# Transformer block with modulated rotary attention and a top-two expert feed-forward

A Trainium2 kernel in raw Bass, and a series of changes to it. Each change is traced through the code, then its result is given.

Each compute engine runs one instruction stream: a pipelined loop over the 128 batch-and-head pairs of the attention, then a loop over 39 blocks of 128 routed rows in `all_blocks`. While batch n is in the heads, the `LATE` pieces of batch n - 1 add the attention result, normalise, route every token and scatter its rows into `xrows`; the last batch's pieces run between the first blocks. The vector engine builds `btab`, which names each block's expert and first row, in two parts: the first `EARLY` blocks from whole blocks already counted, the rest after the last batch. Act fetches the rows of a block with `get`, the tensor engine multiplies, and Pool scatters the results. Counting semaphores order everything, and inside the table each `link` increments `bt` and waits for it.

## The inputs

The reference program's inputs, by name, type and shape:

~~~text
L0_attn_x: float32 [8, 256, 256]
L0_attn_w_qkv: float32 [6144, 256]
L0_attn_w_out: float32 [256, 2048]
L0_ffn_gate_w: float32 [8, 256]
L0_ffn_w1: float32 [8, 512, 256]
L0_ffn_w2: float32 [8, 256, 512]
L0_ffn_w3: float32 [8, 512, 256]
L0_c: float32 [8, 256]
L0_wmod: float32 [256, 1536]
~~~

## The kernel

This version passes the check below. Parts that the changes do not touch are left out, as marked.

~~~python
from contextlib import ExitStack
import concourse.bass as bass
from concourse import mybir
F32 = mybir.dt.float32
F16 = mybir.dt.float16
I32 = mybir.dt.int32
ALU = mybir.AluOpType
ACT = mybir.ActivationFunctionType
AX = mybir.AxisListType
P = 128
B, S, D = 8, 256, 256
H, DH = 16, 128
E, F = 8, 512
T = B * S
NT = T // P
TT = S // P
KT = D // P
NMOD = 6
EPS = 1e-5
GATE_FLOOR = 0.25
W_UP = 64.0
V_UP = 16.0
P_UP = 256.0
O_UP = 16.0
PASSES = ((0, 0), (0, 1), (1, 0))
HQ = 4
NG = H // HQ
FT = F // P
FW = 2 * KT * F + FT * D
FPART = FW // NG
NB = 2 * T // P + E - 1
EARLY = 10
assert ((B - 1) * S * 2 - E * (P - 1)) // P >= EARLY
XS = T + P
XW = D + 2
G_UP = 16.0
FAR = 3.0e38
JITTER = 0.02
M16_AT, EXP_AT, ROUTE_OPS, TABLE_OPS = 13, 14, 26, 23
TABLE_AT = {"count": 0, "experts": 14, "first rows": 17}
CHAIN = {"first": 0, "second": 7, "both": 12, "kept": 15, "weights": 17, "rows": 22}
LATE = ["gate", "add", "statistics", "moments", "normalise", "shift", "transpose", "logits",
        "first", "second", "both", "kept", "weights", "rows", "scatter 0", "scatter 1"]
PREP = ["normalise", "transpose", "modulate", "low half"]
BETWEEN = {-2: ["gate", "add", "statistics", "moments"], -1: ["normalise"], 0: ["shift", "transpose"],
           1: ["logits", "first"], 2: ["second", "both"], 3: ["kept", "weights"],
           4: ["rows", "scatter 0"], 5: ["scatter 1", "count", "tails 0"],
           6: ["experts", "first rows", "tails 1"]}
assert [p for k in BETWEEN for p in BETWEEN[k] if p in LATE] == LATE
TABLE_STAGES = ("count", "experts", "first rows")
TABLE = 24 + E * NT + 2 * NB * E + NT + NB
YR = 2 * (T + 1)
WCOLS = H * 3 * KT * DH
WALL = WCOLS + H * D
NCH = 16
CH = WALL // NCH
ORDER = (0, 1, 2, 3, 12, 4, 5, 6, 7, 13, 8, 9, 10, 14, 11, 15)
STAGES = 3
assert len(ORDER) == NCH and WALL - WCOLS == 4 * CH and WCOLS == 12 * CH
def chunks_before(i):
    if i == -HQ:
        return range(1, STAGES)
    n = STAGES + (i + HQ - 1)
    return range(n, n + 1) if n < NCH else ()
def chunks_for(i):
    heads = min(i + 5, H)
    used = set(range(-(-heads * 3 * KT * DH // CH)))
    if i > 0:
        used |= {12 + n for n in range((i - 1) // (CH // D) + 1)}
    return 1 + max(ORDER.index(n) for n in used)
def build(nc, x, c, wmod, rope, wall, gate_w, fw, table, out, mscr, wscr, xrows, yrows):
    with ExitStack() as ctx:
        def sb(name, shape, dt=F32):
            return ctx.enter_context(nc.sbuf_tensor(name, shape, dt))
        def bank(name):
            return ctx.enter_context(nc.psum_tensor(name, [P, 512], F32))
        def sem(name):
            return ctx.enter_context(nc.semaphore(name))
        arena = sb("arena", [P, E * 2 * FW], F16)
        spans = (2 * WCOLS, 2 * B * KT * S, 2 * H * D, 2 * H * S)
        assert sum(spans) == E * 2 * FW
        cuts = [sum(spans[:i]) for i in range(5)]
        qkv16 = arena[:, cuts[0]:cuts[1]].rearrange("p (a n) -> p a n", a=2)
        hT = arena[:, cuts[1]:cuts[2]].rearrange("p (a b k s) -> p a b k s", a=2, b=B, k=KT)
# ... lines 85 to 210 left out
        block = ctx.enter_context(nc.Block())
        def batch_steps(n, step, late, prep, first=None):
            for g in range(NG):
                for j in range(HQ):
# ... lines 215 to 217 left out
                    if late:
                        late(n - 1, LATE[g * HQ + j])
                    if prep and g * HQ + j < len(PREP):
                        prep(n + 1, PREP[g * HQ + j])
        def run_heads(step, late, prep, first, eng):
            for piece in PREP:
                prep(0, piece)
            for i in range(-HQ, 0):
                first(i)
                step(i, i % HQ, 0, i, 0)
            batch_steps(0, step, None, prep, first)
            with eng.Fori(1, B - 1) as n:
                batch_steps(n, step, late, prep)
            batch_steps(B - 1, step, late, None)
            late(B - 1, "project")
        def head_out(half, h):
            return oT[:, half, h, :]
        def weights_chunk(half, n):
            if n * CH < WCOLS:
                return qkv16[:, half, n * CH:(n + 1) * CH]
            first = (n * CH - WCOLS) // D
            return wo16[:, half, first:first + CH // D, :].rearrange("p h n -> p (h n)")
        def exists(i, ahead):
            return not isinstance(i, int) or 0 <= i + ahead < B * H
        def at(i, b, h, ahead):
            if isinstance(i, int):
                return divmod(i + ahead, H)
            if h + ahead < H:
                return b, h + ahead
            return b + 1, h + ahead - H
        def wait(eng, s, value):
            if not (isinstance(value, int) and value <= 0):
                eng.wait_ge(s, value)
        def all_blocks(step, late, eng):
            for k in range(-2, 8):
                step(k, k % 2, (k - k % 2) // 2, k % 4)
                for piece in BETWEEN.get(k, ()):
                    late(B - 1, piece)
            with eng.Fori(2, (NB - 4) // 4) as r:
                for j in range(4):
                    step(r * 4 + j, j % 2, r * 2 + j // 2, j)
            for k in range((NB - 4) // 4 * 4, NB):
                step(k, k % 2, k // 2, k % 4)
        def has(k, ahead):
            return not isinstance(k, int) or 0 <= k + ahead < NB
        def zero_tails(eng, first):
            eng.wait_ge(tails, 1)
            for e in (first, first + 1):
                row = eng.value_load(free_i[0:1, e:e + 1], min_val=e * XS, max_val=e * XS + T)
                eng.dma_start(xrows[bass.ds(row, P), :], zeros[:, :]) \
                    .then_inc(tails_zero if e < E // 2 else tails_zero_too, 16)
        @block.sync
        def _(sp):
            xt = x.rearrange("(t p) n -> p t n", p=P)
            sp.dma_start(xs[:, 0:TT, :], xt[:, 0:TT, :]).then_inc(x_in, 16)
            def chunk_in(n):
                if n >= STAGES:
                    sp.wait_ge(w_lo, n + 1 - STAGES)
                sp.dma_start(stage[:, 1 + n % STAGES, :], wall[:, ORDER[n] * CH:(ORDER[n] + 1) * CH]) \
                    .then_inc(w_in[n % STAGES], 16)
            for n in range(STAGES):
# ... lines 279 to 281 left out
            chunk_in(STAGES + 1)
            sp.dma_start(stage[:, 0, 0:FPART], fw[0, :, 0:FPART]).then_inc(fw_in, 16)
            for n in range(STAGES + 2, 13):
                chunk_in(n)
# ... lines 286 to 290 left out
            def part_out(b, g):
                sp.wait_ge(fw_lo, b * NG + (g + 1))
                dst = wscr[b, :, :, g * FPART:(g + 1) * FPART] if isinstance(b, int) else \
                    wscr[bass.ds(b, 1), :, :, g * FPART:(g + 1) * FPART].squeeze(0)
                sp.dma_start(dst, split16[:, :, :]).then_inc(fw_out, 16)
            def part_in(b, g):
                src = fw[b, :, g * FPART:(g + 1) * FPART] if isinstance(b, int) else \
                    fw[bass.ds(b, 1), :, g * FPART:(g + 1) * FPART].squeeze(0)
                sp.dma_start(stage[:, 0, 0:FPART], src).then_inc(fw_in, 16)
            def next_part(b, g):
                part_out(b, g)
# ... lines 302 to 332 left out
            for j in range(2):
                sp.wait_ge(y_st[j], 16 * ((NB + 1 - j) // 2))
            results = yrows[0:YR].rearrange("(q r) n -> r q n", q=2)
            def fetch(b):
                for t in range(TT):
                    row = 1 + b * S + t * P
                    sp.dma_start(yg[:, b, :, t, :], results[row:row + P]).then_inc(yg_in[b], 16)
# ... lines 340 to 347 left out
        def _(pool):
# ... lines 349 to 352 left out
            pool.memset(ones16[:, :], 1.0).then_inc(consts, 1)
            pool.dma_start(table_sb[:, :], table).then_inc(scattered, 16)
            pool.wait_ge(consts, 5)
            pool.affine_select(out=ident[:, :], in_=ident[:, :], compare_op=ALU.not_equal, fill=1.0,
# ... lines 357 to 374 left out
            def step(i, j, b, h, g):
                if exists(i, 4):
                    k = j % 2
                    pool.wait_ge(qk_copied, i + 5)
                    pool.tensor_tensor(qkc[:, k, :], qkc[:, k, :], rope_sb[:, 0, :], ALU.mult) \
                        .then_inc(cos_done, 1)
                    pool.wait_ge(cos_done, i + 5)
                    pool.wait_ge(rot_done, i + 5)
                    pool.tensor_tensor(rot[:, k, :], qkc[:, k, :], rot[:, k, :], ALU.add) \
                        .then_inc(rope_done, 1)
                if exists(i, 2):
                    e = ex[:, (j + 2) % 2, :, :]
                    pool.wait_ge(rsummed, i + 3)
                    pool.tensor_tensor(e, e, rsum[:, (j + 2) % 2, :].unsqueeze(2).to_broadcast([P, TT, S]),
                                       ALU.mult).then_inc(normed, 1)
            def late(b, piece):
                if piece == "moments":
                    pool.wait_ge(l2_mv, (b + 1) * (TT + 1))
                    pool.tensor_tensor(rstd[:, 0:TT], mv[:, 0:TT, 1], half_neg[:, 0:TT], ALU.pow) \
                        .then_inc(l2_rstd, 1)
                if piece == "normalise":
                    pool.wait_ge(scattered, b * 64 + 16)
                    pool.wait_ge(l2_z, (b + 1) * TT)
                    pool.wait_ge(m_in, (b + 1) * 16)
                    pool.tensor_tensor(h2[:, :, 0:D], z[:, :, :], mB[:, 2:3, :].to_broadcast([P, TT, D]),
                                       ALU.mult).then_inc(h2_done, 1)
                if piece == "shift":
                    pool.wait_ge(h2_done, b * 2 + 1)
                    pool.tensor_tensor(h2[:, :, 0:D], h2[:, :, 0:D], mB[:, 3:4, :].to_broadcast([P, TT, D]),
                                       ALU.add).then_inc(h2_done, 1)
                if piece in ("tails 0", "tails 1"):
                    zero_tails(pool, 4 + 2 * int(piece[-1]))
                if piece == "scatter 0":
                    pool.wait_ge(rt, (b + 1) * ROUTE_OPS)
                    pool.tensor_tensor(held[:, 0:1], half_neg[:, 0:1], half_neg[:, 1:2], ALU.mult)
                if piece in ("scatter 0", "scatter 1"):
                    q = int(piece[-1])
                    for t in range(TT):
                        pool.indirect_dma_start(
                            xrows, bass.IndirectOffsetOnAxis(ap=slot_i[:, q, t:t + 1], axis=0),
                            h2[:, t, :], None).then_inc(scattered, 16)
            run_heads(step, late, prep, first, pool)
            def put(k, j, r, part):
                if has(k, 0):
# ... lines 419 to 423 left out
                    pool.indirect_dma_start(
                        yrows, bass.IndirectOffsetOnAxis(ap=code_i[:, j:j + 1], axis=0),
                        y_sb[:, j, :], None).then_inc(y_st[j], 16)
            all_blocks(put, late, pool)
            for b in range(B):
# ... lines 429 to 434 left out
        def _(act):
# ... lines 436 to 442 left out
            def first(i):
                if i == -HQ:
                    chunks(chunks_before(i))
            def chunks(places):
                for n in places:
                    act.wait_ge(w_in[n % STAGES], n // STAGES * 16 + 16)
                    act.activation(weights_chunk(0, ORDER[n]), stage[:, 1 + n % STAGES, :], ACT.Copy, scale=W_UP) \
                        .then_inc(w_hi, 1)
# ... lines 451 to 459 left out
            def part_high(part):
                act.wait_ge(fw_in, part * 16 + 16)
                wait(act, fw_out, part * 16)
                act.activation(split16[:, 0, :], stage[:, 0, 0:FPART], ACT.Copy, scale=W_UP) \
                    .then_inc(fw_hi, 1)
            def step(i, j, b, h, g):
                if exists(i, 2):
                    act.wait_ge(t_mm, i + 3)
                    wait(act, s_mm, i + 1)
                    act.activation(qkT[:, j % 2, 0, :], b_t[:, :], ACT.Copy).then_inc(t_hi, 1)
                if exists(i, 3):
                    act.wait_ge(v_mm, i + 4)
                    wait(act, pv_mm, i)
                    act.activation(v16[:, (j + 3) % 4, 0, :], b_v[:, 0:TT * DH], ACT.Copy,
                                   scale=V_UP / W_UP).then_inc(v_hi, 1)
                if exists(i, 4):
                    act.wait_ge(qk_mm, i + 5)
                    wait(act, rope_done, i + 3)
                    act.activation(qkc[:, j % 2, :], b_qk[:, :], ACT.Copy).then_inc(qk_copied, 1)
                if exists(i, 0):
                    act.wait_ge(pv_mm, i + 1)
                    act.activation(head_out(0, h), b_pv[:, 0:S], ACT.Copy,
                                   scale=O_UP / (P_UP * V_UP)).then_inc(o_hi, 1)
                if isinstance(i, int) and i < H:
                    chunks(chunks_before(i + 1))
                if j == 0 and exists(i, -1):
                    part_high(b * NG + g - 1)
                if exists(i, 1):
                    act.wait_ge(pt_mm, i + 2)
                    wait(act, pv_mm, i + 1)
                    act.activation(pT[:, 0, :, :], b_pt[:, :].rearrange("p (k s) -> p k s", k=KT),
                                   ACT.Copy, scale=P_UP).then_inc(pt_hi, 1)
                if exists(i, 2):
                    k = j % 2
                    act.wait_ge(maxed, i + 3)
                    wait(act, pt_mm, i + 1)
                    wait(act, rsummed, i + 1)
                    for t in range(TT):
                        e = act.activation(ex[:, k, t, :], b_s[:, t * S:(t + 1) * S], ACT.Exp,
                                           bias=nmax[:, k, t:t + 1], accum_out=esum[:, k, t:t + 1])
                    e.then_inc(exped, 1)
            def late(b, piece):
                if piece == "project":
                    part_high(B * NG - 1)
                if piece == "transpose":
                    act.wait_ge(h2_t, b + 1)
                    act.activation(h2T[:, :, :], b_ln[:, :].rearrange("p (k s) -> p k s", k=KT), ACT.Copy) \
                        .then_inc(h2_copy, 1)
                if piece in ("tails 0", "tails 1"):
                    zero_tails(act, 2 * int(piece[-1]))
                if piece == "kept":
                    act.wait_ge(rt, b * ROUTE_OPS + EXP_AT)
                    act.activation(ediff[:, :, :, :], diff[:, :, :, :], ACT.Exp).then_inc(rt_exp, 1)
            run_heads(step, late, prep, first, act)
            act.wait_ge(btab_done, 1)
            act.wait_ge(scattered, (B - 1) * 64 + 16)
            def get(k, slot):
                start = act.value_load(btab[0:1, 1, bass.ds(k, 1)], min_val=0, max_val=E * XS - P)
                act.dma_start(xg[:, slot, :], xrows[bass.ds(start, P), :]).then_inc(xg_in[slot], 16)
            get(0, 0)
            get(1, 1)
            def ffn(k, j, r, part):
                if has(k, 2):
                    act.wait_ge(xt_mm, k + 3)
                    wait(act, b_mm, k + 1)
                    act.activation(xT[:, j, 0, :, :], b_t[:, 0:D].rearrange("p (k s) -> p k s", k=KT),
                                   ACT.Copy).then_inc(x_hi, 1)
                if has(k, 4) and not (isinstance(k, int) and EARLY - 4 <= k < EARLY - 2):
                    act.wait_ge(coded, k + 3)
                    get(k + 4, j)
                if has(k, 0):
                    act.wait_ge(gt_mm, k + 1)
                    wait(act, y_mm, k)
                    act.activation(gT[:, 0, :, :], b_pt[:, :].rearrange("p (k s) -> p k s", k=FT), ACT.Copy,
# ... lines 534 to 539 left out
                if has(k, 0):
                    act.wait_ge(y_mm, k + 1)
                    wait(act, y_st[j], r * 16)
                    act.activation(y_sb[:, j, :], b_pv[:, 0:D], ACT.Copy).then_inc(y_out, 1)
                if isinstance(k, int) and k == EARLY - 3:
                    act.wait_ge(coded, EARLY)
                    act.wait_ge(btab_done, 2)
                    act.wait_ge(scattered, B * 64 + 16)
                    act.wait_ge(tails_zero, 16 * (E // 2))
                    act.wait_ge(tails_zero_too, 16 * (E - E // 2))
# ... lines 550 to 557 left out
        def _(dve):
            def low_half(out, full, scale, hi):
                return dve.scalar_tensor_tensor(out=out, in0=full, scalar=scale, in1=hi,
                                                op0=ALU.mult, op1=ALU.subtract)
            def statistics(a, b):
                before = dve_stats[0]
                for t in range(a, b):
# ... lines 565 to 568 left out
                dve.wait_ge(ln_mv, before + b - a)
                dve.tensor_scalar(mv[:, a:b, 1], mv[:, a:b, 1], EPS, None, ALU.add).then_inc(ln_mv, 1)
                dve_stats[0] += b - a + 1
            dve_stats = [0]
# ... lines 573 to 576 left out
            dve.scalar_tensor_tensor(out=c_tanh[:, :], in0=c_tanh[:, :], scalar=1.0, in1=c_sb[:, :],
                                     op0=ALU.add, op1=ALU.mult).then_inc(c_s, 1)
            dve.wait_ge(c_s, 1)
            dve.tensor_scalar(c_silu[:, :, :], c_tanh[:, :].rearrange("p (k b) -> p k b", k=KT), 0.5, None,
                              ALU.mult).then_inc(c_s, 1)
            mod_ps = b_qk[:, 0:2 * KT * B].rearrange("p (m b) -> p m b", b=B)
            def prep(b, piece):
                if piece == "normalise":
                    dve.wait_ge(ln_rstd, b + 1 if isinstance(b, int) else 3)
                    if not isinstance(b, int) or b > 0:
                        dve.wait_ge(ln_lo, b)
                    for t in range(TT):
                        tile = bass.ds(b * TT + t, 1)
                        dve.tensor_scalar(hmod[:, t, :], xs[:, tile, :].squeeze(1),
                                          mv[:, tile, 0:1].squeeze(1), rstd[:, tile],
                                          ALU.subtract, ALU.mult).then_inc(ln_z, 1)
                    if isinstance(b, int) and b == 0:
                        dve.wait_ge(mod_mm, 1)
# ... lines 595 to 599 left out
                if piece == "modulate":
                    dve.wait_ge(ln_hi, b * KT + KT)
                    for kt in range(KT):
                        dve.tensor_scalar(hmod[:, kt, :], b_ln[:, kt * S:(kt + 1) * S],
                                          modT[:, KT + kt, bass.ds(b, 1)], modT[:, kt, bass.ds(b, 1)],
                                          ALU.mult, ALU.add).then_inc(ln_mod, 1)
            def chunks(places):
                for n in places:
                    dve.wait_ge(w_hi, n + 1)
                    low_half(weights_chunk(1, ORDER[n]), stage[:, 1 + n % STAGES, :], W_UP, weights_chunk(0, ORDER[n])) \
                        .then_inc(w_lo, 1)
# ... lines 611 to 613 left out
            def first(i):
                chunks(chunks_before(i))
                if i == -2:
                    dve.wait_ge(g_mm, 1)
                    dve.tensor_scalar(m_row[:, 2, :], b_pv[0:B, 0:D], 1.0, None, ALU.add).then_inc(g_done, 1)
                    dve.tensor_copy(m_row[:, 3, :], b_pv[0:B, D:2 * D]).then_inc(g_done, 1)
                if i == -1:
# ... lines 621 to 624 left out
                if i == 0:
# ... lines 626 to 628 left out
                    dve.scalar_tensor_tensor(out=m_row[:, 0:2, :], in0=g_sign[:, :].rearrange("b (k n) -> b k n", k=2),
                                             scalar=-unit, in1=g_abs[:, :].rearrange("b (k n) -> b k n", k=2),
                                             op0=ALU.add, op1=ALU.mult).then_inc(g_done, 1)
                if i == -1:
                    dve.wait_ge(scattered, 16)
                    dve.tensor_copy(base[:, :], t_base)
                    dve.wait_ge(x_rest_in, 16)
# ... lines 636 to 639 left out
            def part_low(part):
                dve.wait_ge(fw_hi, part + 1)
                low_half(split16[:, 1, :], stage[:, 0, 0:FPART], W_UP, split16[:, 0, :]).then_inc(fw_lo, 1)
            def step(i, j, b, h, g):
                if exists(i, 2):
                    dve.wait_ge(t_hi, i + 3)
                    low_half(qkT[:, j % 2, 1, :], b_t[:, :], 1.0, qkT[:, j % 2, 0, :]).then_inc(t_lo, 1)
                if exists(i, 3):
                    k = (j + 3) % 4
                    dve.wait_ge(v_hi, i + 4)
                    low_half(v16[:, k, 1, :], b_v[:, 0:TT * DH], V_UP / W_UP, v16[:, k, 0, :]) \
                        .then_inc(v_lo, 1)
                if exists(i, 4):
                    k = j % 2
                    dve.wait_ge(qk_copied, i + 5)
                    wait(dve, t_mm, i + 3)
                    r4 = rot[:, k, :].rearrange("p (a f d) -> p a f d", a=TT * 2, f=2)
                    s4 = rope_sb[:, 1, :].rearrange("p (a f d) -> p a f d", a=TT * 2, f=2)
                    dve.tensor_tensor(r4[:, :, 0, :], qk4[:, :, 1, :], s4[:, :, 0, :], ALU.mult)
                    dve.tensor_tensor(r4[:, :, 1, :], qk4[:, :, 0, :], s4[:, :, 1, :], ALU.mult) \
                        .then_inc(rot_done, 1)
                if exists(i, 0):
                    dve.wait_ge(o_hi, i + 1)
                    low_half(head_out(1, h), b_pv[:, 0:S], O_UP / (P_UP * V_UP), head_out(0, h)) \
                        .then_inc(o_lo, 1)
                if exists(i, 2):
                    dve.wait_ge(s_mm, i + 3)
                    wait(dve, exped, i + 1)
                    dve.tensor_reduce(nmax[:, j % 2, :], b_s[:, :].rearrange("p (t s) -> p t s", t=TT),
                                      AX.X, ALU.max, negate=True).then_inc(maxed, 1)
                if exists(i, 1):
                    dve.wait_ge(pt_hi, i + 2)
                    low_half(pT[:, 1, :, :], b_pt[:, :].rearrange("p (k s) -> p k s", k=KT), P_UP,
                             pT[:, 0, :, :]).then_inc(pt_lo, 1)
                if exists(i, 2):
                    dve.wait_ge(exped, i + 3)
                    wait(dve, normed, i + 1)
                    dve.reciprocal(rsum[:, j % 2, :], esum[:, j % 2, :]).then_inc(rsummed, 1)
                if j == 0 and exists(i, -1):
                    part_low(b * NG + g - 1)
            def table(stage, early):
                steps = [TABLE_AT[stage] + (0 if early else TABLE_OPS)]
                def link(ins):
                    steps[0] += 1
                    ins.then_inc(bt, 1)
                    dve.wait_ge(bt, steps[0])
                first = 0 if early else EARLY
                n = EARLY if early else NB - EARLY
                blocks = slice(first, first + n)
                def over_blocks(v):
                    return v.unsqueeze(1).to_broadcast([P, n, E])
                if stage == "count":
                    link(dve.tensor_tensor(cnt[:, :], base[:, :], t_base, ALU.subtract))
                    ks = slice(1, NT) if early else slice(0, NT)
                    link(dve.tensor_tensor(over[:, :, ks], cnt[:, :].unsqueeze(2).to_broadcast([P, E, ks.stop - ks.start]),
                                           t_thr[:, :, ks], ALU.is_ge if early else ALU.is_gt))
                    link(dve.tensor_reduce(cnt[:, :], over[:, :, ks], AX.X, ALU.add))
                    if not early:
                        link(dve.tensor_tensor(cnt[:, :], cnt[:, :], gone[:, :], ALU.subtract))
                    link(dve.tensor_copy(ends[:, 0, :], cnt[:, :]))
                    q = 0
                    for d in (1, 2, 4):
                        link(dve.tensor_copy(ends[:, 1 - q, 0:d], ends[:, q, 0:d]))
                        link(dve.tensor_tensor(ends[:, 1 - q, d:E], ends[:, q, d:E], ends[:, q, 0:E - d], ALU.add))
                        q = 1 - q
                    assert q == 1
                    link(dve.tensor_tensor(shift[:, :], ends[:, q, :], cnt[:, :], ALU.subtract))
                    if early:
                        link(dve.tensor_scalar(gone[:, :], shift[:, :], -1.0, float(EARLY), ALU.mult, ALU.add))
                        link(dve.scalar_tensor_tensor(out=gone[:, :], in0=gone[:, :], scalar=0.0, in1=cnt[:, :],
                                                      op0=ALU.max, op1=ALU.min))
                    else:
                        link(dve.tensor_tensor(shift[:, :], shift[:, :], gone[:, :], ALU.subtract))
                    link(dve.scalar_tensor_tensor(out=shift[:, :], in0=shift[:, :], scalar=float(P), in1=t_base,
                                                  op0=ALU.mult, op1=ALU.subtract))
                if stage == "experts":
                    link(dve.tensor_tensor(bcmp[:, 0:n, :], t_blk[:, 0:n, :], over_blocks(ends[:, 1, :]), ALU.is_ge))
                    link(dve.tensor_reduce(bexp[:, 0:n], bcmp[:, 0:n, :], AX.X, ALU.add))
                    link(dve.tensor_scalar(bexp[:, 0:n], bexp[:, 0:n], E - 1.0, None, ALU.min))
                if stage == "first rows":
                    link(dve.tensor_tensor(bcmp[:, 0:n, :], t_exp[:, 0:n, :],
                                           bexp[:, 0:n].unsqueeze(2).to_broadcast([P, n, E]), ALU.is_equal))
                    link(dve.tensor_tensor(bcmp[:, 0:n, :], bcmp[:, 0:n, :], over_blocks(shift[:, :]), ALU.mult))
                    link(dve.tensor_reduce(brow[:, 0:n], bcmp[:, 0:n, :], AX.X, ALU.add))
                    link(dve.scalar_tensor_tensor(out=brow[:, 0:n], in0=t_blk[:, 0:n, 0], scalar=float(P),
                                                  in1=brow[:, 0:n], op0=ALU.mult, op1=ALU.subtract))
                    link(dve.tensor_scalar(btab[:, 1, blocks], brow[:, 0:n], base[:, E - 1:E], None, ALU.min))
                    link(dve.tensor_scalar(bfirst[:, blocks], bexp[:, 0:n], -1.0, float(E), ALU.mult, ALU.add))
                    dve.tensor_copy(btab[:, 0, blocks], bexp[:, 0:n]).then_inc(btab_done, 1)
                    assert steps[0] == (TABLE_OPS if early else 2 * TABLE_OPS)
            def late(b, piece):
                tiles = bass.ds(b * TT, TT)
                done = [CHAIN.get(piece, 0)]
                def link(ins):
                    done[0] += 1
                    ins.then_inc(rt, 1)
                    dve.wait_ge(rt, b * ROUTE_OPS + done[0])
                if piece == "project":
                    part_low(B * NG - 1)
                if piece in LATE[-3:] and isinstance(b, int) and b == B - 2:
                    table(TABLE_STAGES[LATE[-3:].index(piece)], early=True)
                if piece in TABLE_STAGES:
                    table(piece, early=False)
                if piece == "gate":
                    dve.wait_ge(o_mm, b + 1)
                    dve.wait_ge(m_in, (b + 1) * 16)
                    dve.tensor_tensor(gated[:, :, :], b_acc[:, :].rearrange("p (t n) -> p t n", t=TT),
                                      mB[:, 0:1, :].to_broadcast([P, TT, D]), ALU.mult) \
                        .then_inc(gate_done, 1)
                if piece == "add":
                    dve.wait_ge(gate_done, b + 1)
                    dve.tensor_tensor(z[:, :, :], xs[:, tiles, :], gated[:, :, :], ALU.add) \
                        .then_inc(x1_done, 1)
                if piece == "statistics":
                    dve.wait_ge(x1_done, b + 1)
                    for t in range(TT):
                        dve.bn_stats(stats[:, t, :], z[:, t, :]).then_inc(l2_stat, 1)
                if piece == "moments":
                    dve.wait_ge(l2_stat, (b + 1) * TT)
                    dve.tensor_tensor(xs[:, tiles, :], xs[:, tiles, :], gated[:, :, :], ALU.add)
                    for t in range(TT):
                        dve.bn_aggr(mv[:, t, :], stats[:, t, :]).then_inc(l2_mv, 1)
                    dve.wait_ge(l2_mv, b * (TT + 1) + TT)
                    dve.tensor_scalar(mv[:, 0:TT, 1], mv[:, 0:TT, 1], EPS, None, ALU.add).then_inc(l2_mv, 1)
                if piece == "normalise":
                    dve.wait_ge(l2_rstd, b + 1)
                    for t in range(TT):
                        dve.tensor_scalar(z[:, t, :], z[:, t, :], mv[:, t, 0:1], rstd[:, t:t + 1],
                                          ALU.subtract, ALU.mult).then_inc(l2_z, 1)
                if piece == "first":
                    dve.wait_ge(logit_mm, b + 1)
                    dve.tensor_scalar(h2[:, :, D], t_token[:, tiles], 1.0, None, ALU.mult)
                    link(dve.tensor_copy(lg[:, 0, :, :], b_ln[:, 0:TT * E].rearrange("p (t e) -> p t e", e=E)))
                if piece in ("first", "second"):
# ... lines 774 to 798 left out
                if piece == "weights":
# ... lines 800 to 807 left out
                    if isinstance(b, int) and b == B - 1:
                        dve.tensor_copy(free_i[:, :], base[:, :]).then_inc(tails, 1)
                if piece == "rows":
                    for q in range(2):
                        link(dve.tensor_tensor(srow[:, q, :, :], sel[:, q, :, :], row[:, :, :], ALU.mult))
                    link(dve.tensor_reduce(slot[:, :, :], srow[:, :, :, :], AX.X, ALU.add))
                    link(dve.tensor_scalar(slot_i[:, :, :], slot[:, :, :], 1.0, None, ALU.mult))
                    assert done[0] == ROUTE_OPS
            run_heads(step, late, prep, first, dve)
            def ffn(k, j, r, part):
                if has(k, 2):
# ... lines 819 to 822 left out
                    dve.scalar_tensor_tensor(out=spare[:, j:j + 1], in0=xg[:, j, D:D + 1], scalar=0.0,
                                             in1=t_spare[:, col], op0=ALU.is_equal, op1=ALU.mult) \
                        .then_inc(coding, 1)
                    dve.wait_ge(coding, k * 2 + 6)
                    dve.scalar_tensor_tensor(out=code[:, col], in0=code[:, col], scalar=xg[:, j, D:D + 1],
                                             in1=spare[:, j:j + 1], op0=ALU.add, op1=ALU.add) \
                        .then_inc(coded, 1)
                    dve.wait_ge(x_hi, k + 3)
                    low_half(xT[:, j, 1, :, :], b_t[:, 0:D].rearrange("p (k s) -> p k s", k=KT), 1.0,
                             xT[:, j, 0, :, :]).then_inc(x_lo, 1)
                if has(k, 0):
                    dve.wait_ge(coded, k + 1)
                    wait(dve, y_st[j], r * 16)
                    dve.tensor_scalar(code_i[:, j:j + 1], code[:, bass.ds(k, 1)], 1.0, None, ALU.mult) \
                        .then_inc(code_out, 1)
                    dve.wait_ge(g_hi, k + 1)
                    low_half(gT[:, 1, :, :], b_pt[:, :].rearrange("p (k s) -> p k s", k=FT),
                             G_UP / (2 * W_UP * W_UP), gT[:, 0, :, :]).then_inc(g_lo, 1)
                if has(k, 1):
                    dve.wait_ge(tanhed, k + 2)
                    wait(dve, gg_done, k + 1)
                    dve.scalar_tensor_tensor(out=ua[:, :], in0=th[:, :], scalar=1.0, in1=b_a[(j + 1) % 2][:, :],
                                             op0=ALU.add, op1=ALU.mult).then_inc(u_done, 1)
                if has(k, 1):
                    dve.wait_ge(u_done, k + 2)
                    dve.wait_ge(b_mm, k + 2)
                    dve.tensor_tensor(gg[:, :], ua[:, :], b_s[:, :], ALU.mult).then_inc(gg_done, 1)
            all_blocks(ffn, late, dve)
            def add_result(b):
                rows = xs[:, b * TT:(b + 1) * TT, :]
                dve.wait_ge(fin_gated, b + 1)
                dve.tensor_tensor(rows, rows, yg[:, b, 1, :, :], ALU.add).then_inc(fin_done, 1)
            for b in range(B):
                for t in range(TT):
                    y = yg[:, b, :, t, :]
                    tile = b * TT + t
                    dve.wait_ge(fin_first, tile + 1)
                    dve.scalar_tensor_tensor(out=y[:, 1, :], in0=y[:, 1, :], scalar=wts[:, 1, tile:tile + 1],
                                             in1=y[:, 0, :], op0=ALU.mult, op1=ALU.add).then_inc(fin_both, 1)
                if b > 0:
                    add_result(b - 1)
            add_result(B - 1)
        @block.tensor
        def _(pe):
            pe.wait_ge(c_s, 2)
            pe.wait_ge(wmod_in, 16)
# ... lines 869 to 902 left out
            def tokens(b, t):
                return lambda a, k: hT[:, a, b, k, t * P:(t + 1) * P] if isinstance(b, int) else \
                    hT[:, a, bass.ds(b, 1), k, t * P:(t + 1) * P].squeeze(1)
            def weights(h, first, step, width):
                start = h * (3 * KT * DH) + first
                return lambda a, k: qkv16[:, a, bass.ds(start + k * step, width)]
# ... lines 909 to 919 left out
            def step(i, j, b, h, g):
                if exists(i, 2):
                    pe.wait_ge(rope_done, i + 3)
                    wait(pe, t_lo, i + 2)
                    for a in range(2):
                        for t in range(TT):
                            m = pe.transpose(b_t[:, a * S + t * P:a * S + (t + 1) * P],
                                             rot[:, j % 2, (t * 2 + a) * DH:(t * 2 + a + 1) * DH], ident[:, :])
                    m.then_inc(t_mm, 1)
                if exists(i, 3):
                    bb, hh = at(i, b, h, 3)
                    wait(pe, v_lo, i + 3)
                    for t in range(TT):
                        m = product(b_v[:, t * DH:(t + 1) * DH], tokens(bb, t),
                                    weights(hh, 2 * KT * DH, DH, DH))
                    m.then_inc(v_mm, 1)
                if exists(i, 4):
                    bb, hh = at(i, b, h, 4)
                    if isinstance(hh, int) and hh == 0:
                        pe.wait_ge(ln_lo, bb + 1)
                    wait(pe, rot_done, i + 4)
                    for t in range(TT):
                        m = product(b_qk[:, t * 2 * DH:(t + 1) * 2 * DH], tokens(bb, t),
                                    weights(hh, 0, 2 * DH, 2 * DH))
                    m.then_inc(qk_mm, 1)
                if exists(i, -1):
                    if h > 0:
                        project(i - 1, b, h - 1)
                    else:
                        project(i - 1, b - 1, H - 1)
                if exists(i, 0):
                    pe.wait_ge(pt_lo, i + 1)
                    pe.wait_ge(v_lo, i + 1)
                    wait(pe, o_lo, i)
                    product(b_pv[:, 0:S], lambda a, k: v16[:, j % 4, a, k * DH:(k + 1) * DH],
                            lambda a, k: pT[:, a, k, :]).then_inc(pv_mm, 1)
                if exists(i, 2):
                    q2 = j % 2
                    pe.wait_ge(t_lo, i + 3)
                    wait(pe, exped, i + 2)
                    for t in range(TT):
                        m = product(b_s[:, t * S:(t + 1) * S],
                                    lambda a, k: qkT[:, q2, a, t * P:(t + 1) * P],
                                    lambda a, k: qkT[:, q2, a, S:2 * S], 1)
                    m.then_inc(s_mm, 1)
                if exists(i, 1):
                    pe.wait_ge(normed, i + 2)
                    wait(pe, pt_lo, i + 1)
                    for k in range(KT):
                        for t in range(TT):
                            m = pe.transpose(b_pt[:, k * S + t * P:k * S + (t + 1) * P],
                                             ex[:, (j + 1) % 2, t, k * P:(k + 1) * P], ident[:, :])
                    m.then_inc(pt_mm, 1)
            def late(b, piece):
                if piece == "project":
                    project(b * H + H - 1, b, H - 1)
                if piece == "transpose":
                    pe.wait_ge(h2_done, b * 2 + 2)
                    for kt in range(KT):
                        for t in range(TT):
                            m = pe.transpose(b_ln[:, kt * S + t * P:kt * S + (t + 1) * P],
                                             h2[:, t, kt * P:(kt + 1) * P], ident[:, :])
                    m.then_inc(h2_t, 1)
                if piece == "logits":
                    pe.wait_ge(h2_copy, b + 1)
                    for t in range(TT):
                        for kt in range(KT):
                            m = pe.matmul(b_ln[:, t * E:(t + 1) * E], h2T[:, kt, t * P:(t + 1) * P],
                                          gw_sb[:, kt * E:(kt + 1) * E], start=(kt == 0), stop=(kt == KT - 1))
                    m.then_inc(logit_mm, 1)
                if piece == "kept":
                    pe.wait_ge(rt, b * ROUTE_OPS + M16_AT)
                    for t in range(TT + 1):
                        for k in range(min(t + 1, TT)):
                            m = pe.matmul(b_ln[:, 32 + t * E:32 + (t + 1) * E],
                                          (tri16 if k == t else ones16)[:, :], m16[:, k, :],
                                          start=(k == 0), stop=(k == min(t, TT - 1)))
                    m.then_inc(rank_mm, 1)
# ... lines 998 to 1000 left out
            def expert(k):
                return pe.value_load(btab[0:1, 0, bass.ds(k, 1)], min_val=0, max_val=E - 1)
            def ffn(k, j, r, part):
                if has(k, 2):
                    pe.wait_ge(xg_in[j], r * 16 + 32)
# ... lines 1006 to 1037 left out
def kernel(**inputs):
# ... lines 1039 to 1064 left out
    table = np.concatenate([np.tile(E - e, TT), e * XS, np.tile(P * np.arange(NT), E),
                            np.repeat(blk, E), np.tile(e, NB)]).astype(np.float32)
    token = np.arange(T, dtype=np.float32).reshape(NT, P).T + 1
    spare = np.arange(NB * P, dtype=np.float32).reshape(NB, P).T + YR - (T + 1)
    table = np.concatenate([np.tile(table, (P, 1)), token, spare], axis=1)
# ... lines 1070 to 1074 left out
    aps = [nc.dram_tensor(k, t.shape, F32, kind="ExternalInput").ap() for k, t in data.items()]
    out = nc.dram_tensor("out_x", (B, S, D), F32, kind="ExternalOutput").ap()
    scratch = [nc.dram_tensor(k, shape, dt, kind="Internal").ap() for k, shape, dt in (
# ... lines 1078 to 1083 left out
~~~

## The check

Each version is built for the chip and then run in the instruction-level simulator with its race detector on. The run must end, and the outputs must be finite and agree with the reference within bounds. A version can fail by a data race (a PSUM bank conflict among them), a semaphore race, a deadlock, NaN or inf, wrong values, a read of memory that it has not written, or a refusal by the build. The simulator fills memory that was never written with NaN and refuses most reads of bytes that still belong to an earlier tile.

## Change 1, to the kernel above

~~~diff
--- before.py
+++ after.py
@@ -29,25 +29,25 @@
 FW = 2 * KT * F + FT * D
 FPART = FW // NG
 NB = 2 * T // P + E - 1
-EARLY = 10
-assert ((B - 1) * S * 2 - E * (P - 1)) // P >= EARLY
+EARLY = 14
+assert ((B - 2) * S * 2 - E * (P - 1)) // P >= EARLY
 XS = T + P
 XW = D + 2
 G_UP = 16.0
 FAR = 3.0e38
 JITTER = 0.02
 M16_AT, EXP_AT, ROUTE_OPS, TABLE_OPS = 13, 14, 26, 23
-TABLE_AT = {"count": 0, "experts": 14, "first rows": 17}
 CHAIN = {"first": 0, "second": 7, "both": 12, "kept": 15, "weights": 17, "rows": 22}
 LATE = ["gate", "add", "statistics", "moments", "normalise", "shift", "transpose", "logits",
         "first", "second", "both", "kept", "weights", "rows", "scatter 0", "scatter 1"]
 PREP = ["normalise", "transpose", "modulate", "low half"]
-BETWEEN = {-2: ["gate", "add", "statistics", "moments"], -1: ["normalise"], 0: ["shift", "transpose"],
-           1: ["logits", "first"], 2: ["second", "both"], 3: ["kept", "weights"],
-           4: ["rows", "scatter 0"], 5: ["scatter 1", "count", "tails 0"],
-           6: ["experts", "first rows", "tails 1"]}
+BETWEEN = {-2: ["gate", "add"], -1: ["statistics", "moments"], 0: ["normalise"], 1: ["shift"],
+           2: ["transpose"], 3: ["logits", "first"], 4: ["second"], 5: ["both"], 6: ["kept", "weights"],
+           7: ["rows", "scatter 0", "count"], 8: ["scatter 1", "sum"],
+           9: ["shifts", "experts", "tails 0"], 10: ["first rows", "tails 1"]}
 assert [p for k in BETWEEN for p in BETWEEN[k] if p in LATE] == LATE
-TABLE_STAGES = ("count", "experts", "first rows")
+TABLE_AT = {"count": (0, 0), "sum": (4, 5), "shifts": (10, 11), "experts": (14, 14), "first rows": (17, 17)}
+EARLY_TABLE = {5: "count", 6: "sum", 7: "shifts", 8: "experts", 14: "first rows"}
 TABLE = 24 + E * NT + 2 * NB * E + NT + NB
 YR = 2 * (T + 1)
 WCOLS = H * 3 * KT * DH
@@ -249,11 +249,12 @@
             if not (isinstance(value, int) and value <= 0):
                 eng.wait_ge(s, value)
         def all_blocks(step, late, eng):
-            for k in range(-2, 8):
+            for k in range(-2, 12):
                 step(k, k % 2, (k - k % 2) // 2, k % 4)
-                for piece in BETWEEN.get(k, ()):
-                    late(B - 1, piece)
-            with eng.Fori(2, (NB - 4) // 4) as r:
+                if late:
+                    for piece in BETWEEN.get(k, ()):
+                        late(B - 1, piece)
+            with eng.Fori(3, (NB - 4) // 4) as r:
                 for j in range(4):
                     step(r * 4 + j, j % 2, r * 2 + j // 2, j)
             for k in range((NB - 4) // 4 * 4, NB):
@@ -512,7 +513,7 @@
                     act.activation(ediff[:, :, :, :], diff[:, :, :, :], ACT.Exp).then_inc(rt_exp, 1)
             run_heads(step, late, prep, first, act)
             act.wait_ge(btab_done, 1)
-            act.wait_ge(scattered, (B - 1) * 64 + 16)
+            act.wait_ge(scattered, (B - 2) * 64 + 16)
             def get(k, slot):
                 start = act.value_load(btab[0:1, 1, bass.ds(k, 1)], min_val=0, max_val=E * XS - P)
                 act.dma_start(xg[:, slot, :], xrows[bass.ds(start, P), :]).then_inc(xg_in[slot], 16)
@@ -678,7 +679,7 @@
                 if j == 0 and exists(i, -1):
                     part_low(b * NG + g - 1)
             def table(stage, early):
-                steps = [TABLE_AT[stage] + (0 if early else TABLE_OPS)]
+                steps = [TABLE_AT[stage][0] if early else TABLE_OPS + TABLE_AT[stage][1]]
                 def link(ins):
                     steps[0] += 1
                     ins.then_inc(bt, 1)
@@ -697,13 +698,15 @@
                     if not early:
                         link(dve.tensor_tensor(cnt[:, :], cnt[:, :], gone[:, :], ALU.subtract))
                     link(dve.tensor_copy(ends[:, 0, :], cnt[:, :]))
+                if stage == "sum":
                     q = 0
                     for d in (1, 2, 4):
                         link(dve.tensor_copy(ends[:, 1 - q, 0:d], ends[:, q, 0:d]))
                         link(dve.tensor_tensor(ends[:, 1 - q, d:E], ends[:, q, d:E], ends[:, q, 0:E - d], ALU.add))
                         q = 1 - q
                     assert q == 1
-                    link(dve.tensor_tensor(shift[:, :], ends[:, q, :], cnt[:, :], ALU.subtract))
+                if stage == "shifts":
+                    link(dve.tensor_tensor(shift[:, :], ends[:, 1, :], cnt[:, :], ALU.subtract))
                     if early:
                         link(dve.tensor_scalar(gone[:, :], shift[:, :], -1.0, float(EARLY), ALU.mult, ALU.add))
                         link(dve.scalar_tensor_tensor(out=gone[:, :], in0=gone[:, :], scalar=0.0, in1=cnt[:, :],
@@ -736,9 +739,9 @@
                     dve.wait_ge(rt, b * ROUTE_OPS + done[0])
                 if piece == "project":
                     part_low(B * NG - 1)
-                if piece in LATE[-3:] and isinstance(b, int) and b == B - 2:
-                    table(TABLE_STAGES[LATE[-3:].index(piece)], early=True)
-                if piece in TABLE_STAGES:
+                if isinstance(b, int) and b == B - 2 and LATE.index(piece) in EARLY_TABLE:
+                    table(EARLY_TABLE[LATE.index(piece)], early=True)
+                if piece in TABLE_AT:
                     table(piece, early=False)
                 if piece == "gate":
                     dve.wait_ge(o_mm, b + 1)
~~~

The change raises `EARLY` to 14, builds the early table in five stages spread over the late pieces of batch `B - 2`, and spreads the last batch's pieces over blocks -2 to 10. Two things are to be checked: whether every row that `get` reads for the early blocks is covered by `scattered` at `(B - 2) * 64 + 16`, and whether `TABLE_AT` matches the increments of `bt` in both builds.

`EARLY_TABLE` puts the early "count" at `LATE` index 5 of batch 6. That batch's logits reach `lg` only at "first", index 8, so `base` holds no row after batch 5. `ALU.is_ge` over thresholds from 128 up counts whole blocks alone, and (6 * 512 - 8 * 127) // 128 = 16 of them cover the 14 early ones.

Four scatters add 64 per batch and the table load adds 16, so `(B - 2) * 64 + 16` is 400. Pool's "normalise" waits for that same 400 before any scatter of batch 6. The Trainium skill (DMA: Bandwidth & Descriptors) warns that a later DMA in flight can fill such a count; here none can be, so the early rows have landed.

The early stages link 4, 6, 4, 3 and 6 operations: starts 0, 4, 10, 14, 17 and total 23. The late "count" has one more and "shifts" one fewer: 5, 6, 3, 3, 6, so 0, 5, 11, 14, 17 above 23. "first rows" follows block 10, before Act waits for `btab_done` 2 in block 11.

Verdict: it passes the check.

Result: the version passed the check.

## Change 2, on top of change 1

~~~diff
--- before.py
+++ after.py
@@ -705,8 +705,7 @@
                         link(dve.tensor_tensor(ends[:, 1 - q, d:E], ends[:, q, d:E], ends[:, q, 0:E - d], ALU.add))
                         q = 1 - q
                     assert q == 1
-                if stage == "shifts":
-                    link(dve.tensor_tensor(shift[:, :], ends[:, 1, :], cnt[:, :], ALU.subtract))
+                    link(dve.tensor_tensor(shift[:, :], ends[:, q, :], cnt[:, :], ALU.subtract))
                     if early:
                         link(dve.tensor_scalar(gone[:, :], shift[:, :], -1.0, float(EARLY), ALU.mult, ALU.add))
                         link(dve.scalar_tensor_tensor(out=gone[:, :], in0=gone[:, :], scalar=0.0, in1=cnt[:, :],
@@ -841,6 +840,9 @@
                     dve.wait_ge(g_hi, k + 1)
                     low_half(gT[:, 1, :, :], b_pt[:, :].rearrange("p (k s) -> p k s", k=FT),
                              G_UP / (2 * W_UP * W_UP), gT[:, 0, :, :]).then_inc(g_lo, 1)
+                if isinstance(k, int):
+                    for piece in BETWEEN.get(k - 1, ()):
+                        late(B - 1, piece)
                 if has(k, 1):
                     dve.wait_ge(tanhed, k + 2)
                     wait(dve, gg_done, k + 1)
@@ -850,7 +852,7 @@
                     dve.wait_ge(u_done, k + 2)
                     dve.wait_ge(b_mm, k + 2)
                     dve.tensor_tensor(gg[:, :], ua[:, :], b_s[:, :], ALU.mult).then_inc(gg_done, 1)
-            all_blocks(ffn, late, dve)
+            all_blocks(ffn, None, dve)
             def add_result(b):
                 rows = xs[:, b * TT:(b + 1) * TT, :]
                 dve.wait_ge(fin_gated, b + 1)
~~~

The change folds the table's "shifts" operations into "sum", and makes the vector engine issue the last batch's late pieces inside the next block's `ffn` instead of after each block. Two things are to be checked: whether each `late` piece in `ffn` is reached without a circular wait against the other engines' pieces, and whether the `bt` counts of `TABLE_AT` hold with "shifts" issuing no operation.

In `ffn(k)` the vector engine reaches entry k - 1 of `BETWEEN` after the `g_lo` of block k. Its printed waits before that are on values of step k or earlier, such as `x_hi` and `g_hi`, and on `y_st[j]` at `r * 16`, the put of block k - 2. Pool's "moments", "normalise" and "scatter 0" wait for a vector piece of their own entry, but that put stands before them on Pool.

No Act or tensor-engine piece needs a vector piece of its own entry. Their "kept", entry 6, needs `rt` counts 14 and 13, both inside "both", entry 5, issued in `ffn(6)`. "first rows", entry 10, falls in `ffn(11)`, which is unrolled. Act's wait for `btab_done` 2 stands at the end of that block, past its `y_out`, so no circle closes.

"sum" now links 6 + 4 operations early, from 4 to 14, and 6 + 3 late, from 5 to 14. "experts" starts at 14 in both builds. "shifts" matches no `if stage` and issues nothing.

Verdict: it passes the check.

Result: the version passed the check.

## Change 3, to the kernel above

~~~diff
--- before.py
+++ after.py
@@ -703,7 +703,8 @@
                         link(dve.tensor_tensor(ends[:, 1 - q, d:E], ends[:, q, d:E], ends[:, q, 0:E - d], ALU.add))
                         q = 1 - q
                     assert q == 1
-                    link(dve.tensor_tensor(shift[:, :], ends[:, q, :], cnt[:, :], ALU.subtract))
+                if stage == "shifts":
+                    link(dve.tensor_tensor(shift[:, :], ends[:, 1, :], cnt[:, :], ALU.subtract))
                     if early:
                         link(dve.tensor_scalar(gone[:, :], shift[:, :], -1.0, float(EARLY), ALU.mult, ALU.add))
                         link(dve.scalar_tensor_tensor(out=gone[:, :], in0=gone[:, :], scalar=0.0, in1=cnt[:, :],
~~~

The change takes the operations on `shift` and `gone` out of the "count" stage of `table`, puts them under `stage == "shifts"`, and names `ends[:, 1, :]` directly. Two things are to be checked: whether the increments of `bt` issued before "experts" add up to its start in `TABLE_AT`, and whether `shift` and `gone` are written before they are read.

`TABLE_STAGES` holds "count", "experts" and "first rows", and `late` passes no other name, so the block under `if stage == "shifts":` is never issued. The early "count" now links `cnt`, `over`, `cnt` and the copy into `ends`, four operations, and then two for each of d = 1, 2, 4. That is ten, and `bt` stands at 10.

`TABLE_AT` still starts "experts" at 14, the count with the four missing operations. Its first `link` issues the comparison into `bcmp`, whose input `ends[:, 1, :]` the prefix sum has written. The comparison raises `bt` to 11, and `link` then waits for 15. In the printed lines only the `link` of `table` increments `bt`, always from the vector engine, and every further `link` stands behind this wait in the same stream. The vector engine waits for itself, and the engines that need its later results stop in turn.

`shift` and `gone` are indeed never written, but their first readers are in the early "first rows" and the late "count". Both come after the wait that cannot end, so the deadlock is met first.

Verdict: it deadlocks.

Result: the version deadlocked.

~~~text
DeadlockException: Deadlock detected!
simulate(): machine quiescent with 20 timeline(s) still parked — deadlock:
  Core 0: DVE waits for an instruction of its own.
  The program has branches, so an instruction said to be still to come may never run.
  Core 0: DVE is stuck at I-4140 (TensorReduce, kernel.py:718): bt (Sem172) is 11 and must be >= 15. DVE I-4140 (TensorReduce, kernel.py:718) would add 1, but DVE is stuck at it; 27 more instructio
~~~

## Change 4, on top of change 2

~~~diff
--- before.py
+++ after.py
@@ -705,7 +705,8 @@
                         link(dve.tensor_tensor(ends[:, 1 - q, d:E], ends[:, q, d:E], ends[:, q, 0:E - d], ALU.add))
                         q = 1 - q
                     assert q == 1
-                    link(dve.tensor_tensor(shift[:, :], ends[:, q, :], cnt[:, :], ALU.subtract))
+                if stage == "shifts":
+                    link(dve.tensor_tensor(shift[:, :], ends[:, 1, :], cnt[:, :], ALU.subtract))
                     if early:
                         link(dve.tensor_scalar(gone[:, :], shift[:, :], -1.0, float(EARLY), ALU.mult, ALU.add))
                         link(dve.scalar_tensor_tensor(out=gone[:, :], in0=gone[:, :], scalar=0.0, in1=cnt[:, :],
~~~

The change moves the operations on `shift` and `gone` out of the "sum" stage of `table` into a "shifts" stage of their own, which reads `ends[:, 1, :]`. Two things are to be checked: whether `ends[:, 1, :]` and `cnt` keep their values from "sum" to "shifts" in both builds, and whether each stage's start in `TABLE_AT` equals the `bt` increments issued before it.

In "sum", `q` starts at 0 and flips after d = 1, 2 and 4, so the last pass writes `ends[:, 1, :]` and `assert q == 1` holds. That is the half "shifts" names. In the printed lines `ends` is written only in "count" and "sum", and `cnt` only in "count".

The early stages run at `LATE` indices 5, 6, 7, 8 and 14 of batch 6, and the late ones at entries 7, 8, 9, 9 and 10 of `BETWEEN`. The late "count" therefore follows the early "first rows", and neither buffer changes between "sum" and "shifts". Each `link` waits on `bt` before the next operation, so the values have been written. `gone` from the early "shifts" is likewise intact for the late "count" and "shifts".

Early, "count" links 4 operations, "sum" 6, "shifts" 4, "experts" 3 and "first rows" 6: starts 0, 4, 10, 14, 17. Late, they link 5, 6, 3, 3 and 6: starts 0, 5, 11, 14, 17, above `TABLE_OPS` 23. These are the pairs in `TABLE_AT`, and both builds end on the asserted 23 and 46.

Verdict: it passes the check.

Result: the version passed the check.

## Change 5, on top of change 2

~~~diff
--- before.py
+++ after.py
@@ -43,8 +43,8 @@
 PREP = ["normalise", "transpose", "modulate", "low half"]
 BETWEEN = {-2: ["gate", "add"], -1: ["statistics", "moments"], 0: ["normalise"], 1: ["shift"],
            2: ["transpose"], 3: ["logits", "first"], 4: ["second"], 5: ["both"], 6: ["kept", "weights"],
-           7: ["rows", "scatter 0", "count"], 8: ["scatter 1", "sum"],
-           9: ["shifts", "experts", "tails 0"], 10: ["first rows", "tails 1"]}
+           7: ["rows", "scatter 0"], 8: ["scatter 1", "count"], 9: ["sum", "tails 0"],
+           10: ["shifts", "experts", "tails 1"], 11: ["first rows"]}
 assert [p for k in BETWEEN for p in BETWEEN[k] if p in LATE] == LATE
 TABLE_AT = {"count": (0, 0), "sum": (4, 5), "shifts": (10, 11), "experts": (14, 14), "first rows": (17, 17)}
 EARLY_TABLE = {5: "count", 6: "sum", 7: "shifts", 8: "experts", 14: "first rows"}
@@ -705,7 +705,8 @@
                         link(dve.tensor_tensor(ends[:, 1 - q, d:E], ends[:, q, d:E], ends[:, q, 0:E - d], ALU.add))
                         q = 1 - q
                     assert q == 1
-                    link(dve.tensor_tensor(shift[:, :], ends[:, q, :], cnt[:, :], ALU.subtract))
+                if stage == "shifts":
+                    link(dve.tensor_tensor(shift[:, :], ends[:, 1, :], cnt[:, :], ALU.subtract))
                     if early:
                         link(dve.tensor_scalar(gone[:, :], shift[:, :], -1.0, float(EARLY), ALU.mult, ALU.add))
                         link(dve.scalar_tensor_tensor(out=gone[:, :], in0=gone[:, :], scalar=0.0, in1=cnt[:, :],
~~~

The change gives "shifts" its own stage in `table` again and moves the last batch's table stages one block later in `BETWEEN`, "first rows" to entry 11. Two things are to be checked: whether the `bt` increments of each stage match `TABLE_AT`, and whether `ffn` issues the late "first rows" so that `btab_done` reaches 2 for the wait at `EARLY - 3`.

"shifts" issues four links early and three late. With "sum" at six, the starts are 0, 4, 10, 14, 17 and 0, 5, 11, 14, 17, as `TABLE_AT` has them. The `bt` counts hold.

The vector engine calls `all_blocks(ffn, None, dve)`, so its late pieces come only from `BETWEEN.get(k - 1, ())` in `ffn`, under `isinstance(k, int)`. Entry 11 belongs to k = 12. `all_blocks` unrolls -2 to 11, and block 12 is the first of `Fori(3, (NB - 4) // 4)`, where k is no integer. The final integers, 32 to 38, look up entries 31 to 37, which do not exist. The late "first rows" is therefore never issued, and the early one leaves `btab_done` at 1.

In `ffn(11)`, where k equals `EARLY - 3`, Act waits for `btab_done` 2. The ordinary `get` skips k = 10 and 11, so slot 0 has had the even blocks from 0 to 12, seven fetches, 112. In `ffn(12)` the tensor engine waits for `xg_in[0]` at 6 * 16 + 32 = 128, and the vector engine's first printed operation there reads `xg[:, j, D:D + 1]` of that same fetch. Nobody can move.

Verdict: it deadlocks.

Result: the version deadlocked.

~~~text
DeadlockException: Deadlock detected!
simulate(): machine quiescent with 5 timeline(s) still parked — deadlock:
  The program has branches, so an instruction said to be still to come may never run.
  Core 0: ACT is stuck at I-2555 (EventSemaphore, just before kernel.py:518): btab_done (Sem173) is 1 and must be >= 2. Everything found on this core that adds to it has run; DVE I-4300 (TensorCopy, kernel.py:731) is the last in program order.
  Core 0: PE is stuck at I-12123 (FusedRegOps, just before kernel.py:1014): xg_in0 (Sem174) is 112 and must be >= 128. ACT I-2570 (DMACopy, kernel.py:519) would add 16, but comes 6 instructions after I-2555, where ACT is stuck; 4 more instructions would add to it.
[cut]
~~~
